# A change to a kernel

A Trainium2 kernel in raw Bass. Each change is traced through the code before it is run; then its result is given, and at the end why.

## The inputs

From the reference program:

~~~python
kernel_name = 'mk_audio_tower_d4_tok_aud1d256_r4_574c9d'
~~~

The reference program's inputs, by name, type and shape:

~~~text
x: float32 [64, 4000]
L0_attn_Wq: float32 [64, 64]
L0_attn_bq: float32 [64]
L0_attn_Wk: float32 [64, 64]
L0_attn_bk: float32 [64]
L0_attn_Wv: float32 [64, 64]
L0_attn_bv: float32 [64]
L0_attn_Wo: float32 [64, 64]
L0_attn_bo: float32 [64]
L0_ffn_Wr: float32 [64, 8]
L0_ffn_br: float32 [8]
L0_ffn_W1: float32 [8, 64, 128]
L0_ffn_b1: float32 [8, 128]
L0_ffn_W2: float32 [8, 128, 64]
L0_ffn_b2: float32 [8, 64]
L0_ffn_gamma: float32 [64]
L0_ffn_beta: float32 [64]
L1_attn_W_Q: float32 [64, 64]
L1_attn_W_K: float32 [64, 64]
L1_attn_W_V: float32 [64, 64]
L1_ffn_ln1_w: float32 [64]
L1_ffn_ln2_w: float32 [64]
L1_ffn_wq: float32 [64, 64]
L1_ffn_wk: float32 [32, 64]
L1_ffn_wv: float32 [32, 64]
L1_ffn_wo: float32 [64, 64]
L1_ffn_router_w: float32 [8, 64]
L1_ffn_w1: float32 [8, 170, 64]
L1_ffn_w2: float32 [8, 64, 170]
L1_ffn_w3: float32 [8, 170, 64]
L2_attn_W_embed: float32 [3, 192, 64]
L2_attn_b_embed: float32 [3, 192]
L2_attn_W_out: float32 [64, 192]
L2_attn_b_out: float32 [64]
L2_ffn_attention_mask: float32 [8, 1, 1, 1024]
L2_ffn_wr: float32 [64, 1]
L2_ffn_br: float32 [1]
L2_ffn_w1: float32 [64, 256]
L2_ffn_b1: float32 [256]
L2_ffn_w2: float32 [256, 64]
L2_ffn_b2: float32 [64]
L3_attn_Wqkv: float32 [64, 1536]
L3_attn_Wout: float32 [512, 64]
L3_attn_bout: float32 [64]
L3_ffn_gate_w: float32 [64, 8]
L3_ffn_gate_b: float32 [8]
L3_ffn_w1: float32 [8, 64, 256]
L3_ffn_b1: float32 [8, 256]
L3_ffn_w2: float32 [8, 256, 64]
L3_ffn_b2: float32 [8, 64]
~~~

## The kernel

This version passes the check below. Parts that the changes do not touch are left out, as marked.

~~~python
import itertools
import math
from contextlib import ExitStack
import numpy as np
import concourse.bass as bass
from concourse import mybir
F32 = mybir.dt.float32
BF16 = mybir.dt.bfloat16
ALU = mybir.AluOpType
ACT = mybir.ActivationFunctionType
AX = mybir.AxisListType
BATCH, SAMPLES = 64, 4000
C = 64
# ... lines 14 to 16 left out
OFF = T - PT
ROWS = (OFF, PT)
PAIRS = BATCH // 2
# ... lines 20 to 22 left out
TRANSPOSED = ("L2_attn_W_out",)
PER = {
    "att3.const_loaded": 5,
    "att3.yT_ready": 2,
    "att3.qk_ready": 5,
    "att3.qk_done": 5,
    "att0.const_loaded": 8,
    "att0.exp_ready": 4,
    "att0.kept": 2,
# ... lines 32 to 38 stand in the diff
    "att0.stored": 2,
    "att1.const_loaded": 11,
    "att1.exp_ready": 4,
    "att1.kept": 2,
    "att1.loaded": 2,
    "att1.m_done": 2,
    "att1.max_ready": 4,
    "att1.memset_done": 2,
    "att1.qm_ready": 2,
# ... lines 48 to 122 left out
class Program:
    def __init__(self, nc, block):
        self.nc, self.block = nc, block
        self.spare, self.taken, self.gates = [], [], {}
# ... lines 127 to 148 left out
    def one(self):
        self.fired += 1
        return self.sem, self.unit
    def after(self, i, k=None):
        k = self.per - 1 if k is None else k
        return self.sem, (i * self.per + (self.per + k + 2)) * self.unit
# ... lines 155 to 166 left out
    def one(self, u):
        self.fired += 1
        return self.sems[u], 16
    def after(self, n, u):
        return self.sems[u], (n - u) * (8 * self.per) + 16 * self.per + self.start
    def lagging(self, n, u):
        return self.sems[u], (n - u) * (8 * self.per) + 16
class Stage:
    def __init__(self, pr, name):
        self.pr, self.nc, self.name, self.events, self.ctx = pr, pr.nc, name, {}, ExitStack()
        self.before, self.used = pr.last.events if pr.last else {}, []
        self.side = pr.side = "left" if pr.side == "right" else "right"
        pr.last = self
# ... lines 180 to 191 left out
    def event(self, name, dma=False, bodies=1):
        s = self.events[name] = Event(self, name, 16 if dma else 1)
        s.loops = bodies
        return s
# ... lines 196 to 199 left out
    def sb(self, name, shape, dt=F32):
        return self.ctx.enter_context(self.nc.sbuf_tensor(f"{self.name}_{name}", shape, dt, side=self.side))
    def held(self, engine):
        gate = self.pr.gates.get(engine.engine)
        if gate is None:
            gate = self.pr.gates[engine.engine] = self.nc.alloc_semaphore(name=f"held_{len(self.pr.gates)}")
# ... lines 206 to 210 left out
        for _, run in itertools.groupby(enumerate(old), lambda x: x[1] - x[0]):
# ... lines 212 to 222 left out
def bc(ap, n):
    return bass.AP(ap.tensor, ap.offset, [list(x) for x in ap.ap] + [[0, n]])
def bcm(ap, at, n):
    a = [list(x) for x in ap.ap]
    return bass.AP(ap.tensor, ap.offset, a[:at] + [[0, n]] + a[at:])
def load_pair(sp, tile, dram, i, width=C):
    src = dram[bass.ds(i * 2, 2)]
    return [sp.dma_start(tile[:, t, :, :], bass.AP(src.tensor, src.offset + t * OFF * width,
                                                   [[width, PT], [T * width, 2], [1, width]]))
            for t in range(2)]
def store_pair(sp, dram, tile, i, width=C):
    dst = dram[bass.ds(i * 2, 2)]
    return [sp.dma_start(bass.AP(dst.tensor, dst.offset + t * OFF * width,
# ... lines 236 to 238 left out
    def __init__(self, st, rows, groups, bodies=1, name="norm"):
# ... lines 240 to 275 left out
def stage_tokenizer(pr, A, h):
# ... lines 277 to 281 left out
    COLS = PG * BATCH
# ... lines 283 to 285 left out
    with Stage(pr, "tok") as st:
        xs = st.sb("samples", [TAPS, AHEAD, PG, BATCH])
# ... lines 288 to 300 left out
        const_loaded = st.event("const_loaded", dma=True)
        loaded = [st.event(f"loaded{k}", dma=True, bodies=len(range(k, GROUPS, AHEAD))) for k in range(AHEAD)]
# ... lines 303 to 310 left out
        stored = [st.event(f"stored{c}", dma=True) for c in range(len(CHUNKS))]
# ... lines 312 to 316 left out
        block = pr.block
        def load(sp, s):
# ... lines 319 to 322 left out
            sp.dma_start(xs[:, k, :, :], bass.AP(src.tensor, src.offset, [[BATCH, TAPS], [32 * BATCH, PG],
                                                                         [1, BATCH]])).then_inc(
# ... lines 325 to 327 left out
        def store(sp, c):
            q = pairs(c)
            sp.wait_ge(*out_ready.after(c))
            for w2 in range(2):
                n = min(q.stop, Q - w2) - q.start
                dst = h[:, 2 * q.start + w2:2 * q.start + w2 + 1, :]
                sp.dma_start(bass.AP(dst.tensor, dst.offset, [[T * C, BATCH], [2 * C, n], [1, C]]),
                             out[w2 * BATCH:(w2 + 1) * BATCH, q.start:q.start + n, :]).then_inc(
                    *stored[c].one())
        @block.sync
        def _(sp):
            st.begin(sp)
# ... lines 340 to 344 left out
        def _(sp):
            load(sp, 0)
            for half in range(2):
                sp.dma_start(dft[half * 64:(half + 1) * 64, :], A["const_dft"][:, :]).then_inc(*const_loaded.one())
            for s in range(1, GROUPS):
                load(sp, s)
                for c in chunk_at(s, 9):
                    store(sp, c)
        @block.tensor
        def _(pe):
            pe.wait_ge(*st.begun())
            st.held(pe)
            for s in range(GROUPS + 1):
                if s < GROUPS:
# ... lines 359 to 361 left out
                    for q in range(PG):
                        ins = pe.matmul(pI[:, u, q * BATCH:(q + 1) * BATCH], wt[:, k, q, :], xs[:, k, q, :],
# ... lines 364 to 367 left out
                else:
# ... lines 369 to 371 left out
                    for q in range(PG):
                        for w2 in range(2):
                            r = slice(w2 * 64, (w2 + 1) * 64)
                            ins = pe.matmul(pM[r, u, q * 2 * NF:(q + 1) * 2 * NF],
                                            kw[r, u, q * BATCH:(q + 1) * BATCH], dft[r, :], start=True, stop=True)
# ... lines 377 to 416 left out
        def _(v):
# ... lines 418 to 423 left out
            for s in range(SLOTS):
# ... lines 425 to 457 left out
                for c in chunk_at(s, 6):
# ... lines 459 to 465 left out
                    mirror = bass.AP(lo.tensor, lo.offset + NF - 2,
# ... lines 467 to 471 left out
        def _(sp):
            for c in range(len(CHUNKS)):
                if CHUNKS[c][1] + 9 >= GROUPS:
                    store(sp, c)
            for c in range(len(CHUNKS)):
                sp.wait_ge(*stored[c].after(0))
# ... lines 478 to 487 left out
    def __init__(self, st, bodies, name="norm", rows=PT, groups=4, ways=1, about=True):
# ... lines 489 to 563 left out
def streamed(sp, ahead, keep, store, lead=4):
# ... lines 565 to 587 left out
def transpose_rows(pe, dst, src, ident):
    for b in range(2):
        for t in range(2):
            ins = pe.transpose(dst[:, b, t * OFF:t * OFF + ROWS[t]], src[0:ROWS[t], t, b, :],
                               ident[0:ROWS[t], 0:ROWS[t]])
    return ins
def const(sp, signal, dst, src):
    sp.dma_start(dst, src).then_inc(*signal.one())
def row(ap):
    return bass.AP(ap.tensor, ap.offset, [[0, 1]] + [list(x) for x in ap.ap])
def every_row(ap, rows):
    return bass.AP(ap.tensor, ap.offset, [[0, rows]] + [list(x) for x in ap.ap])
class Rank:
# ... lines 601 to 606 left out
    def select(self, v, i, w, sel, chain):
# ... lines 608 to 610 left out
        v.tensor_tensor(self.eq[:, :, :, :], other, own, ALU.is_equal).then_inc(*chain.one())
        v.wait_ge(*chain.latest(i))
        v.tensor_tensor(self.eq[:, :, :, :].rearrange("p g e f -> p g (e f)"),
                        self.eq[:, :, :, :].rearrange("p g e f -> p g (e f)"),
                        bcm(self.earlier[:, :], 1, self.g), ALU.mult).then_inc(*chain.one())
        v.wait_ge(*chain.latest(i))
        v.tensor_tensor(self.gt[:, :, :, :], self.gt[:, :, :, :], self.eq[:, :, :, :], ALU.add).then_inc(
            *chain.one())
        v.wait_ge(*chain.latest(i))
# ... lines 620 to 626 stand in the diff
    STEPS, PERIOD = 8, 4
    WAVES, ROUNDS = 12, 8
    with Stage(pr, "att0") as st:
        norm = HalfNorm(st, bodies=WAVES)
        tail = HalfNorm(st, bodies=WAVES, name="tail")
        F = st.sb("F", [PT, 2, 2, 2, C])
        X = st.sb("X", [PT, 2, 2, 2, C])
        xn = st.sb("xn", [PT, 2, 2, C])
        H1 = st.sb("H1", [PT, 2, 2, 2, C])
# ... lines 636 to 644 left out
        xT = st.sb("xT", [2 * C, 2, T])
        qT = st.sb("qT", [128, 2, 2, T])
        kT = st.sb("kT", [128, PERIOD, 2, T])
        qmT = st.sb("qmT", [128, 2, T])
        V = st.sb("V", [PT, 2, 2, 2 * H, 32])
        M = st.sb("M", [PT, 2, 2, H, 32])
        E = st.sb("E", [PT, 2, 2, 2, H, T])
        OT = st.sb("OT", [128, 2, T])
# ... lines 653 to 659 stand in the diff
        kept = st.transfers("kept", bodies=ROUNDS)
        stored = st.transfers("stored", bodies=ROUNDS)
        names = """xn_ready xT_done xT_ready qk_done k_ready v_done v_ready s_done max_ready m_done qm_ready
            st_done exp_ready o_done OT_ready turned den_ready ob_ready back oT_ready y_done biased h_ready mean_done
            mean_ready"""
# ... lines 665 to 671 stand in the diff
        def ahead(sp, n, u):
            sp.wait_ge(*norm.centered.lagging(n))
            st.held(sp)
            for ins in load_pair(sp, F[:, u, :, :, :], h, n):
                ins.then_inc(*loaded.one(u))
        def keep(sp, n, u):
            sp.wait_ge(*h_ready.lagging(n))
            st.held(sp)
# ... lines 680 to 687 left out
        def _(sp):
            st.begin(sp)
            const(sp, const_loaded, ident[:, :], A["const_ident"])
            const(sp, const_loaded, wq[:, :], A["att0_wq"])
            const(sp, const_loaded, wk[:, :], A["att0_wk"])
            const(sp, const_loaded, wv[:, :], A["att0_wv"])
            const(sp, const_loaded, wo[:, :], A["att0_wo"])
            const(sp, const_loaded, bqk[:, :], A["att0_bqk"])
            const(sp, const_loaded, bv[:, :], every_row(A["att0_bv"], PT))
            const(sp, const_loaded, bo[:, :], every_row(A["L0_attn_bo"], PT))
# ... lines 698 to 704 left out
        def _(sp):
            opened(sp, ahead, keep)
            streamed(sp, ahead, keep, store, 6)
# ... lines 708 to 737 left out
        def _(pe):
# ... lines 739 to 743 left out
            def project(w, n, u, at):
                for b in range(2):
                    r = slice(b * C, (b + 1) * C)
                    ins = pe.matmul(pQ[:, b, at:at + T], w[r, :], xT[r, u % 2, :], start=True, stop=True)
# ... lines 748 to 831 left out
            def post(n, u, step):
# ... lines 833 to 844 left out
                if step == 5:
# ... lines 846 to 848 left out
                    if since(n, 2):
                        pe.wait_ge(*mean_ready.after(n - 2))
# ... lines 851 to 883 left out
            def sums(n, u, step):
                if step == 1 and isinstance(n, int) and n == PAIRS - 1:
                    pe.wait_ge(*h_ready.after(n))
                    pe.wait_ge(*mean_ready.before(n))
# ... lines 888 to 890 left out
        def _(a):
# ... lines 892 to 921 left out
            def take(n):
                a.wait_ge(*mean_done.after(n))
                a.activation(mean[:, bass.ds(n * 2, 2)], pX[:, 256:258], ACT.Copy,
                             scale=1.0 / T).then_inc(*mean_ready.one())
# ... lines 926 to 1002 left out
                if step == 6:
                    tail.spread(v, n, 1e-5)
            waves(v, (pre, proj, front, main, post, ends, nothing), STEPS, PERIOD)
        yield
        @block.sync
        def _(sp):
            nearly(sp, keep, store)
        yield
        @block.sync
# ... lines 1012 to 1029 stand in the diff
        ones = st.sb("ones", [B, 128])
        z = st.sb("z", [B, E])
        s1 = st.sb("s1", [B, 1])
        p = st.sb("p", [B, E])
        ld = st.sb("load", [B, E])
        hot = st.sb("hot", [B, 3, E])
        sel = st.sb("sel", [B, E])
        pick = st.sb("pick", [B, 4, E])
        number = st.sb("number", [B, E])
        got = st.sb("got", [B, 4])
        spread = st.sb("spread", [B, 3, B])
        hotT = st.sb("hotT", [E, 3, B])
        rank = Rank(st, B, 1, 2)
        const_loaded = st.event("const_loaded", dma=True)
        memset_done = st.event("memset_done")
        logits = st.event("logits")
# ... lines 1046 to 1049 left out
        expd = st.event("expd")
        hot_ready = st.event("hot_ready")
        hot_turned = st.event("hot_turned")
        hotT_ready = st.event("hotT_ready")
        spread_ready = st.event("spread_ready")
        everywhere = st.event("everywhere")
        biases = st.event("biases")
        w = hot[:, 2, :]
        block, before = pr.block, st.before
# ... lines 1059 to 1066 stand in the diff
            const(sp, const_loaded, b1[:, :], A["ffn0_b1"])
            const(sp, const_loaded, b2[:, :], A["L0_ffn_b2"])
        yield
        yield
        pL = st.psum("pL", [B, 2, E])
# ... lines 1072 to 1080 stand in the diff
            st.held(pe)
            pe.wait_ge(*before["h_ready"].after(PAIRS - 1))
# ... lines 1083 to 1089 stand in the diff
            for k in range(3):
                ins = pe.transpose(pH[:, k, :], hot[:, k, :], ident[0:B, 0:B])
            ins.then_inc(*hot_turned.one())
            pe.wait_ge(*spread_ready.after(0))
            pe.matmul(pG[:, :, :].rearrange("p k b -> p (k b)"), ones[:, :],
                      spread[:, :, :].rearrange("p k b -> p (k b)"), start=True, stop=True).then_inc(
                *everywhere.one())
            pe.wait_ge(*hotT_ready.after(0))
            pe.matmul(pB[:, 0:2, :].rearrange("p k b -> p (k b)"), b1[:, :],
# ... lines 1099 to 1105 stand in the diff
            a.wait_ge(*st.begun())
            st.held(a)
            for k in range(3):
                a.wait_ge(*shifted.after(0, k))
                a.activation(z[:, :], z[:, :], ACT.Exp).then_inc(*expd.one())
        @block.vector
        def _(v):
            v.wait_ge(*st.begun())
            st.held(v)
            def link(ins):
                ins.then_inc(*vec.one())
                v.wait_ge(*vec.latest(0))
            def softmax(k, src, dst, sig):
                link(v.reduce_max(s1[:, :], src, AX.X))
                v.tensor_scalar(z[:, :], src, s1[:, 0:1], None, ALU.subtract).then_inc(*shifted.one())
                v.wait_ge(*expd.after(0, k))
                if k == 2:
                    link(v.tensor_tensor(z[:, :], z[:, :], sel[:, :], ALU.mult))
                link(v.reduce_sum(s1[:, :], z[:, :], AX.X))
# ... lines 1125 to 1132 stand in the diff
            link(v.tensor_scalar(ld[:, :], pL[:, 1, :], float(T), None, ALU.mult))
            link(v.reciprocal(ld[:, :], ld[:, :]))
            link(v.tensor_scalar(ld[:, :], ld[:, :], capacity, 1.0, ALU.mult, ALU.min))
            link(v.tensor_tensor(p[:, :], p[:, :], ld[:, :], ALU.mult))
            softmax(1, p[:, :], w, vec)
            v.wait_ge(*const_loaded.after(0))
            link(rank.select(v, 0, w.rearrange("p (g e) -> p g e", g=1),
                             sel[:, :].rearrange("p (g e) -> p g e", g=1), vec))
            softmax(2, w, w, vec)
# ... lines 1142 to 1145 left out
            for r in range(2):
                v.tensor_tensor(pick[:, r, :], hot[:, r, :], w, ALU.mult)
                ins = v.tensor_tensor(pick[:, 2 + r, :], hot[:, r, :], number[:, :], ALU.mult)
            link(ins)
            link(v.reduce_sum(got[:, :], pick[:, :, :], AX.X))
            link(v.scalar_tensor_tensor(got[:, 2:3], got[:, 2:3], float(E), got[:, 3:4], ALU.mult, ALU.add))
            v.tensor_tensor(spread[:, :, :], bcm(ident[0:B, 0:B], 1, 3), bc(got[:, 0:3], B), ALU.mult).then_inc(
                *spread_ready.one())
# ... lines 1154 to 1165 stand in the diff
def stage_ffn0(pr, A, h, extra, gates, chosen):
    E, F = EXPERTS, 128
    STEPS, PERIOD, WAVES = 4, 8, 16
    with Stage(pr, "ffn0") as st:
        norm = HalfNorm(st, bodies=WAVES)
        Fi = st.sb("F", [PT, PERIOD, 2, 2, C])
        xn = st.sb("xn", [PT, 4, 2, 2, C])
        H1 = st.sb("H1", [PT, 2, 2, 2, C])
# ... lines 1174 to 1190 left out
        const_loaded = st.event("const_loaded", dma=True)
# ... lines 1192 to 1202 left out
        block, before = pr.block, st.before
# ... lines 1204 to 1211 left out
        def weights_of(sp, n, u):
# ... lines 1213 to 1217 left out
            for b in range(2):
                e = sp.value_load(chosen[0:1, bass.ds(n * 2 + b, 1)], min_val=0, max_val=E * E - 1)
                sp.dma_start(W[:, u, b, :], A["ffn0_pairs"][bass.ds(e, 1)].rearrange(
# ... lines 1221 to 1234 left out
        def _(sp):
            st.begin(sp)
            for n in range(2):
                ahead(sp, n, n)
            const(sp, const_loaded, ident[:, :], A["const_ident"])
            const(sp, const_loaded, gamma[:, :], every_row(A["L0_ffn_gamma"], PT))
            const(sp, const_loaded, beta[:, :], every_row(A["L0_ffn_beta"], PT))
# ... lines 1242 to 1248 left out
        def _(sp):
            sp.wait_ge(*before["vec"].after(0))
            for i in range(6):
                slot(sp, i, i % PERIOD)
            with sp.Fori(0, 3) as j:
                for v in range(PERIOD):
                    slot(sp, j * PERIOD + (6 + v), (6 + v) % PERIOD)
            for i in range(30, PAIRS + 1):
                slot(sp, i, i % PERIOD)
        @block.gpsimd
        def _(g):
# ... lines 1260 to 1275 left out
            def main(n, u, step):
                if step == 0:
# ... lines 1278 to 1281 left out
                    g.tensor_tensor(w2[:, u % 2, :, :, :],
                                    W[:, u % 2, :, 2 * F:2 * F + 2 * C].rearrange("p b (k c) -> p b k c", k=2),
                                    bc(gates[:, bass.ds(n, 1), :, :].rearrange("p o b k -> p (o b) k"), C),
# ... lines 1285 to 1379 left out
        def _(v):
# ... lines 1381 to 1391 left out
            def proj(n, u, step):
                if step == 2:
                    if since(n, 2):
                        v.wait_ge(*yT_ready.after(n - 2))
                    v.tensor_copy(own[:, u % 2, :], extra[:, bass.ds(n, 1), :].rearrange(
# ... lines 1397 to 1437 left out
        def _(sp):
            for i in range(PAIRS + 1, PAIRS + 3):
                slot(sp, i, i % PERIOD)
        yield
        @block.sync
        def _(sp):
            for i in range(PAIRS + 3, PAIRS + 5):
                slot(sp, i, i % PERIOD)
            for n in (PAIRS - 2, PAIRS - 1):
                sp.wait_ge(*stored.after(n, n % 2))
LOW = T + PT
def stage_retention1(pr, A, h):
    STEPS, WAVES, ROUNDS = 4, 6, 8
    with Stage(pr, "ret1") as st:
# ... lines 1452 to 1465 left out
        const_loaded = st.event("const_loaded", dma=True)
# ... lines 1467 to 1475 left out
        block, before = pr.block, st.before
# ... lines 1477 to 1492 left out
        def _(sp):
            st.begin(sp)
            cl = const_loaded
            const(sp, cl, ident[:, :], A["const_ident"])
            const(sp, cl, w[:, :, :], A["ret1_w"].rearrange("c (k f) -> c k f", k=5))
            for b in range(2):
                const(sp, cl, cs[b * C:(b + 1) * C, :, :], A["const_rope64"].rearrange("s c t -> c s t"))
            const(sp, cl, decay[:, :], A["const_decay"])
        yield
        @block.sync
        def _(sp):
            sp.wait_ge(*before["stored"].after(0, 0))
            sp.wait_ge(*before["stored"].after(1, 1))
            opened(sp, ahead, keep)
# ... lines 1507 to 1513 left out
        def _(sp):
            streamed(sp, ahead, keep, store, 5)
# ... lines 1516 to 1539 left out
        def _(pe):
# ... lines 1541 to 1570 left out
            def main(n, u, step):
                if step == 0:
# ... lines 1573 to 1575 left out
                    for t in range(2):
                        for b in range(2):
                            r = slice(b * C, (b + 1) * C)
                            out, at = ((slice(0, T), 0), (slice(T, LOW), OFF))[t]
                            ins = pe.matmul(pS[:, b, out], qkT[r, 1, at:at + PT], qkT[r, 0, at:T], start=True,
# ... lines 1581 to 1652 left out
        def _(sp):
            nearly(sp, keep, store)
        yield
        @block.sync
        def _(sp):
            closed(sp, store, stored)
def stage_attention1(pr, A, h, hx_dram, flatT_dram, mix_dram):
# ... lines 1660 to 1662 left out
    E = EXPERTS
    STEPS, PERIOD, WAVES = 8, 4, 12
    with Stage(pr, "att1") as st:
# ... lines 1666 to 1679 left out
        wr = st.sb("wr", [2 * C, 2 * E])
        ln = st.sb("ln", [2 * C, 2])
        cs = st.sb("cos_sin", [128, 2, T])
        ones = st.sb("ones", [128, 1])
# ... lines 1684 to 1693 left out
        of = st.sb("of", [PT, 4 * H, D])
# ... lines 1695 to 1707 left out
        const_loaded = st.event("const_loaded", dma=True)
# ... lines 1709 to 1724 left out
        block, before = pr.block, st.before
# ... lines 1726 to 1735 left out
        def store(sp, n, u):
# ... lines 1737 to 1742 left out
            sp.dma_start(flatT_dram[bass.ds(n, 1), :, :].rearrange("o c t -> (o c) t"),
                         flT[:, u, :]).then_inc(*handed_on.one(u))
        def store_mix(sp, n, u):
            sp.wait_ge(*mixT_ready.after(n))
            st.held(sp)
            sp.dma_start(mix_dram[bass.ds(n * 2, 2), :, :].rearrange("b e t -> (b e) t"),
                         mixT[:, u, :]).then_inc(*mix_stored.one(u))
        @block.sync
        def _(sp):
            st.begin(sp)
            cl = const_loaded
            const(sp, cl, ident[:, :], A["const_ident"])
            const(sp, cl, cs[:, :, :], A["const_rope16"].rearrange("s c t -> c s t"))
            const(sp, cl, mask[:, 0, :], A["const_maskQ"])
            const(sp, cl, mask[:, 1, :], A["const_maskK"])
            const(sp, cl, wqk[:, :, :], A["att1_wqk"].rearrange("c (k f) -> c k f", k=4))
            const(sp, cl, wv[:, :], A["att1_wv"])
            const(sp, cl, wo[:, :], A["att1_wo"])
            const(sp, cl, wr[:, :], A["att1_wr"])
            const(sp, cl, ln[:, :], A["att1_ln"])
            const(sp, cl, ones[:, :], A["att1_ones"])
            const(sp, cl, ties[:, :], every_row(A["const_ties"], PT))
        yield
        @block.sync
        def _(sp):
            sp.wait_ge(*before["stored"].after(0, 0))
            sp.wait_ge(*before["stored"].after(1, 1))
            for n in range(2):
                ahead(sp, n, n)
                keep(sp, n, n)
# ... lines 1773 to 1846 left out
        def _(pe):
# ... lines 1848 to 1852 left out
            def turned_rows(dst, src):
                for t in range(2):
                    ins = pe.transpose(dst[:, t * OFF:t * OFF + ROWS[t]], src[0:ROWS[t], t, :],
# ... lines 1856 to 2018 left out
            def last(n, u, step):
                if step == 1:
# ... lines 2021 to 2024 left out
                    for t in range(2):
                        ins = pe.matmul(pX[0:PT, t * 2 * E:(t + 1) * 2 * E], flT[:, u % 2, t * OFF:t * OFF + PT],
                                        wr[:, :], start=True, stop=True)
# ... lines 2028 to 2093 left out
        def _(v):
# ... lines 2095 to 2110 left out
            def rotate(n, k):
# ... lines 2112 to 2115 left out
                else:
                    v.wait_ge(*k_ready.before(n))
                    v.scalar_tensor_tensor(turn[:, k, 0, :, :], pQ[:, :, 0:T], ones[:, 0:1],
# ... lines 2119 to 2200 left out
        def _(sp):
            for n in (PAIRS - 4, PAIRS - 3):
                store(sp, n, n % 2)
                keep(sp, n + 2, n % 2)
                store_mix(sp, n - 2, n % 2)
        yield
        @block.sync
        def _(sp):
            for n in (PAIRS - 2, PAIRS - 1):
                store(sp, n, n % 2)
                store_mix(sp, n - 2, n % 2)
            for n in (PAIRS - 2, PAIRS - 1):
                store_mix(sp, n, n % 2)
            for n in (PAIRS - 2, PAIRS - 1):
                sp.wait_ge(*stored.after(n, n % 2))
                sp.wait_ge(*handed_on.after(n, n % 2))
                sp.wait_ge(*mix_stored.after(n, n % 2))
# ... lines 2218 to 2232 left out
        self.st = st
# ... lines 2234 to 2258 left out
def stage_experts1(pr, A, h, hx_dram, flatT_dram, mix_dram):
    E, NCH = EXPERTS, 12
    with Stage(pr, "moe1") as st:
# ... lines 2262 to 2273 left out
        const_loaded = st.event("const_loaded", dma=True)
# ... lines 2275 to 2285 left out
        block, before = pr.block, st.before
        def load_x(sp, n, u):
            sp.wait_ge(*gate_done.lagging(n))
            st.held(sp)
            src = flatT_dram[bass.ds(n, 1), :, :]
            own = mix_dram[bass.ds(n * 2, 2), :, :]
            sp.dma_start(x[:, u, :], src.rearrange("o c t -> (o c) t")).then_inc(*x_loaded.one(u))
            for b in range(2):
                rows = slice(b * C, (b + 1) * C)
                sp.dma_start(share[rows, u, :, :].rearrange("c e t -> c (e t)"),
                             bass.AP(own.tensor, own.offset + b * E * T, [[0, C], [1, E * T]])
# ... lines 2297 to 2308 left out
        def _(sp):
            st.begin(sp)
            for half in range(2):
                rows = slice(half * C, (half + 1) * C)
                const(sp, const_loaded, w1[rows, :, :], A["w1_chunks"].rearrange("c (n f) -> c n f", f=128))
                const(sp, const_loaded, w3[rows, :, :], A["w3_chunks"].rearrange("c (n f) -> c n f", f=128))
            const(sp, const_loaded, w2[:, :, :], A["w2_chunks"].rearrange("(n p) c -> p n c", p=128))
            const(sp, const_loaded, ident[:, :], A["const_ident"])
        yield
        @block.sync
        def _(sp):
            sp.wait_ge(*before["stored"].after(0, 0))
            sp.wait_ge(*before["stored"].after(1, 1))
            sp.wait_ge(*before["handed_on"].after(0, 0))
            sp.wait_ge(*before["handed_on"].after(1, 1))
            sp.wait_ge(*before["mix_stored"].after(0, 0))
            sp.wait_ge(*before["mix_stored"].after(1, 1))
            for n in range(2):
                load_x(sp, n, n)
                load_h(sp, n, n)
# ... lines 2329 to 2333 left out
        def _(sp):
            with sp.Fori(0, PAIRS // 2 - 2) as j:
                for u in range(2):
                    n = j * 2 + u
                    load_x(sp, n + 2, u)
                    store(sp, n, u)
                    load_h(sp, n + 2, u)
        @block.gpsimd
        def _(g):
            g.wait_ge(*st.begun())
            st.held(g)
            def front(n, u):
                g.wait_ge(*x_loaded.after(n, u))
                g.wait_ge(*gate_done.lagging(n))
                st.held(g)
                g.tensor_tensor(xe[:, u, :, :], share[:, u, :, :], bcm(x[:, u, :], 1, E), ALU.mult).then_inc(
                    *xe_ready.one())
            def main(n, u, ahead):
                ahead()
            pipelined(g, front, main)
# ... lines 2354 to 2410 left out
        def _(a):
            a.wait_ge(*st.begun())
            st.held(a)
            def front(n, u, k):
                a.wait_ge(*gate_done.after(n, k))
                a.activation(sl[:, k % 3, :, :], pH[:, k % 3, :, 0:T], ACT.Silu).then_inc(*silu_ready.one())
            def main(n, u, ahead):
                for step in range(NCH):
                    ahead(step)
                    if step == 6:
                        a.wait_ge(*y_done.after(n))
                        a.activation(yT[:, :], pY[:, 0:T], ACT.Copy).then_inc(*yT_ready.one())
            pipelined(a, front, main, steps=NCH)
# ... lines 2424 to 2444 left out
        def _(sp):
            for n in (PAIRS - 4, PAIRS - 3):
                load_x(sp, n + 2, n % 2)
                store(sp, n, n % 2)
                load_h(sp, n + 2, n % 2)
        yield
        @block.sync
        def _(sp):
            for n in (PAIRS - 2, PAIRS - 1):
                store(sp, n, n % 2)
            for n in (PAIRS - 2, PAIRS - 1):
                sp.wait_ge(*stored.after(n, n % 2))
def stage_attention2(pr, A, h):
# ... lines 2458 to 2463 left out
    with Stage(pr, "att2") as st:
# ... lines 2465 to 2487 left out
        const_loaded = st.event("const_loaded", dma=True)
# ... lines 2489 to 2500 left out
        def parts(dram, n):
            d = dram[bass.ds(n * 2, 2)]
            return [(j, r, bass.AP(d.tensor, d.offset + (j * TH + r.start) * C,
                                   [[C, r.stop - r.start], [T * C, 2], [1, C]]))
                    for j in range(HEADS) for r in (slice(0, EVEN), slice(EVEN, TH))]
        block, before = pr.block, st.before
# ... lines 2507 to 2511 left out
        def store(sp, n, u):
            sp.wait_ge(*h_ready.after(n))
            st.held(sp)
            for j, r, dst in parts(h, n):
                sp.dma_start(dst, H1[r, u, j, :, :]).then_inc(*stored.one(u))
        @block.sync
        def _(sp):
            st.begin(sp)
            cl = const_loaded
            const(sp, cl, ident[:, :], A["const_ident"])
            const(sp, cl, we[:, :, :, :], A["L2_attn_W_embed"].rearrange("n (k w) c -> w n k c", k=2))
            const(sp, cl, be[:, :, :], A["att2_be"].rearrange("w (n k) -> w n k", k=2))
            const(sp, cl, wo[:, :, :], A["L2_attn_W_outT"].rearrange("(k w) c -> w k c", k=2))
            const(sp, cl, bo[:, :], every_row(A["L2_attn_b_out"], TH))
        yield
        @block.sync
        def _(sp):
            sp.wait_ge(*before["stored"].after(0, 0))
            sp.wait_ge(*before["stored"].after(1, 1))
            for n in range(2):
                ahead(sp, n, n)
# ... lines 2533 to 2540 left out
        def _(sp):
            for n in range(2, 6):
                ahead(sp, n, n % 2)
            with sp.Fori(0, (PAIRS - 6) // 2) as j:
                for u in range(2):
                    n = j * 2 + u
                    ahead(sp, n + 6, u)
                    store(sp, n, u)
            for n in range(PAIRS - 6, PAIRS - 4):
                store(sp, n, n % 2)
# ... lines 2551 to 2580 left out
        def _(pe):
# ... lines 2582 to 2585 left out
            for hd in range(HEADS):
                for b in range(2):
                    r = slice(b * C, (b + 1) * C)
                    at = slice(hd * C, (hd + 1) * C)
                    for k in range(2):
                        w = we[:, hd, k, :]
                        first, last = k == 0, k == 1
                        pe.matmul(pX[r, at], w, w, start=first, stop=last)
                    for k in range(2):
                        w = we[:, hd, k, :]
                        first, last = k == 0, k == 1
                        pe.matmul(pA[r, at], w, wo[:, k, :], start=first, stop=last)
# ... lines 2598 to 2643 left out
            def ends(n, u, step):
# ... lines 2645 to 2651 left out
                if step == 3:
# ... lines 2653 to 2656 left out
                    for b in range(2):
                        for hd in range(HEADS):
                            g = b * HEADS + hd
                            at = (2 * hd + b) * C
                            ins = pe.matmul(pO[:, at:at + C], PTr[:, g * TH:(g + 1) * TH],
# ... lines 2662 to 2759 left out
        def _(sp):
            for n in (PAIRS - 4, PAIRS - 3):
                store(sp, n, n % 2)
        yield
        @block.sync
        def _(sp):
            closed(sp, store, stored)
def stage_depths2(pr, A, h):
    F, KEEP = 256, int(0.5 * T) - 1
    STEPS, WAVES, ROUNDS = 5, 6, 8
    with Stage(pr, "mod2") as st:
# ... lines 2771 to 2780 left out
        wr = st.sb("wr", [2 * C, PT])
        br = st.sb("br", [PT, 1])
# ... lines 2783 to 2795 left out
        const_loaded = st.event("const_loaded", dma=True)
# ... lines 2797 to 2805 left out
        block, before = pr.block, st.before
# ... lines 2807 to 2822 left out
        def _(sp):
            st.begin(sp)
            cl = const_loaded
            const(sp, cl, ident[:, :], A["const_ident"])
            for b in range(2):
                r = slice(b * C, (b + 1) * C)
                const(sp, cl, w1[r, :], A["L2_ffn_w1"])
                const(sp, cl, wr[r, :], A["wr_wide"])
            const(sp, cl, b1[:, :], A["mod2_b1"])
            const(sp, cl, w2[:, :, :], A["L2_ffn_w2"].rearrange("(k f) c -> f k c", k=2))
            const(sp, cl, b2[:, :], A["mod2_b2"])
            const(sp, cl, br[:, :], every_row(A["mod2_br"], PT))
            const(sp, cl, ties[:, :, :], A["const_order"])
        yield
        @block.sync
        def _(sp):
            sp.wait_ge(*before["stored"].after(0, 0))
            sp.wait_ge(*before["stored"].after(1, 1))
            opened(sp, ahead, keep)
# ... lines 2842 to 2849 left out
        def _(sp):
            streamed(sp, ahead, keep, store, 5)
# ... lines 2852 to 2883 left out
        def _(pe):
# ... lines 2885 to 2899 left out
            def proj(n, u, step):
                if step == 2:
# ... lines 2902 to 2905 left out
                    for b in range(2):
                        r = slice(b * C, (b + 1) * C)
                        ins = pe.matmul(pW[:, b, 0:T], wr[r, :], xT[r, :], start=True, stop=True)
# ... lines 2909 to 2944 left out
        def _(a):
# ... lines 2946 to 2956 left out
            def proj(n, u, step):
                if step == 2:
# ... lines 2959 to 2962 left out
                    a.activation(W[:, u, :, :], pW[:, :, 0:T], ACT.Identity, bias=br[:, 0:1]).then_inc(
# ... lines 2964 to 3021 left out
        def _(sp):
            nearly(sp, keep, store)
        yield
        @block.sync
        def _(sp):
            closed(sp, store, stored)
def stage_attention3(pr, A, h):
# ... lines 3029 to 3034 left out
    with Stage(pr, "att3") as st:
# ... lines 3036 to 3059 left out
        Z = st.sb("Z", [PT, 2, 2, 2, T])
# ... lines 3061 to 3065 left out
        const_loaded = st.event("const_loaded", dma=True)
# ... lines 3067 to 3082 left out
        block, before = pr.block, st.before
# ... lines 3084 to 3099 left out
        def _(sp):
            st.begin(sp)
            cl = const_loaded
            const(sp, cl, ident[:, :], A["const_ident"])
            const(sp, cl, wo[:, :, :], A["L3_attn_Wout"].rearrange("(k n) c -> n k c", k=HP))
            const(sp, cl, wT[:, :, :, :], A["att3_WT"].rearrange("(p k n) c -> n p k c", p=3, k=HP))
            const(sp, cl, bo[0:C, :], A["L3_attn_bout"].rearrange("(c o) -> c o", o=1))
            const(sp, cl, diag[:, :, :], A["const_self"])
        yield
        @block.sync
        def _(sp):
            sp.wait_ge(*before["stored"].after(0, 0))
            sp.wait_ge(*before["stored"].after(1, 1))
            opened(sp, ahead, keep)
# ... lines 3114 to 3120 left out
        def _(sp):
            streamed(sp, ahead, keep, store, 4)
# ... lines 3123 to 3156 left out
        def _(pe):
# ... lines 3158 to 3161 left out
            for hp in range(HP):
                at = slice(hp * C, (hp + 1) * C)
                for b in range(2):
                    o = slice(b * C, (b + 1) * C)
                    for c in range(2):
                        r = slice(c * D, (c + 1) * D)
                        pe.matmul(pQ[o, c, at], wT[r, 0, hp, :], wT[r, 1, hp, :], start=True, stop=True)
                    for c, bank in ((0, pX), (1, pO)):
                        r = slice(c * D, (c + 1) * D)
                        ins = pe.matmul(bank[o, at], wT[r, 2, hp, :], wo[r, hp, :], start=True, stop=True)
# ... lines 3172 to 3358 left out
        def _(v):
# ... lines 3360 to 3372 left out
            for c, bank in ((0, pX), (1, pO)):
                at = slice(c * C, (c + 1) * C)
                v.tensor_scalar(wqk[:, :].rearrange("p (k n) -> p k n", k=HP)[:, :, at],
                                pQ[:, c, 0:HP * C].rearrange("p (k n) -> p k n", k=HP), SCALE, None, ALU.mult)
                ins = v.tensor_copy(wvo[:, :].rearrange("p (k n) -> p k n", k=HP)[:, :, at],
# ... lines 3378 to 3459 left out
        def _(sp):
            nearly(sp, keep, store)
        yield
        @block.sync
        def _(sp):
            closed(sp, store, stored)
def stage_switch3(pr, A, h, mix_dram, out):
    E, F = EXPERTS, 256
    NCH = E * 2
    ROOM = max(1, math.ceil(1.25 * BATCH * T / E))
# ... lines 3470 to 3472 left out
    with Stage(pr, "sw3") as st:
# ... lines 3474 to 3504 left out
        Z = st.sb("Z", [2 * C, 2, T])
        acc = st.sb("acc", [2 * C, 2, T])
        ok = st.sb("ok", [2 * C, T])
        const_loaded = st.event("const_loaded", dma=True)
# ... lines 3509 to 3522 left out
        block, before = pr.block, st.before
# ... lines 3524 to 3533 left out
        def spread(sp, n, u):
            own = mix_dram[bass.ds(n * 2, 2), :, :]
# ... lines 3536 to 3542 left out
            for b in range(2):
                sp.dma_start(share[b * C:(b + 1) * C, u, :, :].rearrange("c e t -> c (e t)"),
                             bass.AP(own.tensor, own.offset + b * E * T, [[0, C], [1, E * T]])
# ... lines 3546 to 3552 left out
        def _(sp):
            st.begin(sp)
            cl = const_loaded
            const(sp, cl, ident[:, :], A["const_ident"])
            for b in range(2):
                const(sp, cl, w1[b * C:(b + 1) * C, :, :], A["L3_ffn_w1T"].rearrange("c (n f) -> c n f", f=128))
            const(sp, cl, b1[:, :], A["b1_columns"])
            const(sp, cl, w2[:, :, :], A["L3_ffn_w2"].rearrange("e (k f) c -> f (e k) c", k=2))
            const(sp, cl, b2[:, :], A["sw3_b2"])
            const(sp, cl, wg[:, :], A["sw3_wg"])
            const(sp, cl, bg[:, :], every_row(A["sw3_bg"], PT))
            const(sp, cl, upto_f[:, :], A["const_upto"])
            const(sp, cl, first[:, :], every_row(A["const_first"], PT))
        yield
        @block.sync
        def _(sp):
            sp.wait_ge(*before["stored"].after(0, 0))
            sp.wait_ge(*before["stored"].after(1, 1))
            for n in range(2):
                ahead(sp, n, n % 2)
# ... lines 3573 to 3640 left out
        def _(pe):
# ... lines 3642 to 3646 left out
            def gate(n, u, x):
# ... lines 3648 to 3659 left out
                if s == 1:
                    pe.wait_ge(*xT_ready.after(n))
                    st.held(pe)
                    for t in range(2):
                        at = slice(t * 2 * E, (t + 1) * 2 * E)
                        ins = pe.matmul(pX[0:PT, at], xT[:, u, t * OFF:t * OFF + PT], wg[:, :], start=True,
# ... lines 3666 to 3763 left out
        def _(v):
# ... lines 3765 to 3782 left out
            def gate(n, u, x):
# ... lines 3784 to 3786 left out
                if s == 1:
                    logits = pX[0:PT, 0:4 * E].rearrange("p (g e) -> p g e", g=4)
                    v.wait_ge(*l_done.after(n))
                    v.tensor_tensor(raw[:, :, :], logits, bcm(bg[:, :], 1, 4), ALU.add).then_inc(*l_raw.one())
# ... lines 3791 to 3827 left out
            def shared(n, u, e):
# ... lines 3829 to 3833 left out
                dst = Z[:, e % 2, :] if e else acc[:, u % 2, :]
                v.scalar_tensor_tensor(dst, pY[:, e % 2, 0:T], b2[:, e:e + 1], share[:, u % 2, e, :], ALU.add,
# ... lines 3836 to 3873 left out
        def _(sp):
            for n in (PAIRS - 2, PAIRS - 1):
                sp.wait_ge(*stored.after(n, n % 2))
def joined(stages):
    last = iter(())
    for stage in stages:
        next(stage)
        next(last, None)
        next(stage)
        next(last, None)
        next(stage)
        last = stage
    for _ in range(2):
# ... lines 3887 to 3899 stand in the diff
                      stage_router0(pr, A, mean, extra, gates, chosen), stage_ffn0(pr, A, h, extra, gates, chosen),
                      stage_retention1(pr, A, h), stage_attention1(pr, A, h, hx, flatT, mix),
                      stage_experts1(pr, A, h, hx, flatT, mix), stage_attention2(pr, A, h), stage_depths2(pr, A, h),
                      stage_attention3(pr, A, h), stage_switch3(pr, A, h, mix, out))
            joined(stages)
    nc.clear_and_free_semaphores(pr.taken + [pr.begun] + list(pr.gates.values()))
    nc.all_engine_barrier()
    if MISCOUNTED:
        raise ValueError(f"events per iteration differ from PER: {MISCOUNTED}")
# ... lines 3909 to 3985 left out
def kernel(**inputs):
# ... lines 3987 to 4055 left out
    A = {k[3:]: nc.dram_tensor(k, a.shape, _mybir.dt.from_np(a.dtype), kind="ExternalInput").ap()
         for k, a in arrays.items()}
    out = nc.dram_tensor("out", (BATCH, T, C), F32, kind="ExternalOutput").ap()
# ... lines 4059 to 4061 left out
~~~

## The check

Each version is built for the chip and then run in the instruction-level simulator with its race detector on. The run must end, and the outputs must be finite and agree with the reference within bounds. A version can fail by a data race, a semaphore race, a deadlock, NaN or inf, wrong values, a read of memory that it has not written, or a refusal by the build. The simulator fills memory that was never written with NaN and refuses most reads of bytes that still belong to an earlier tile.

## Change 1, to the kernel above

~~~diff
--- before.py
+++ after.py
@@ -32,7 +32,6 @@
     "att0.loaded": 2,
     "att0.m_done": 2,
     "att0.max_ready": 4,
-    "att0.mean_stored": 2,
     "att0.qm_ready": 2,
     "att0.s_done": 4,
     "att0.st_done": 4,
@@ -620,7 +619,7 @@
         v.reduce_sum(self.rank[:, :, :], self.gt[:, :, :, :], AX.X).then_inc(*chain.one())
         v.wait_ge(*chain.latest(i))
         return v.tensor_scalar(sel, self.rank[:, :, :], float(self.k), None, ALU.is_lt)
-def stage_attention0(pr, A, h, mean_dram):
+def stage_attention0(pr, A, h, mean):
     H, D = 4, 16
     DV = D + 1
     ROOM = 128 // H
@@ -653,7 +652,6 @@
         rden = st.sb("rden", [PT, 4 * H])
         ob = st.sb("ob", [PT, 4 * H, D], BF16)
         oT = st.sb("oT", [2 * C, T])
-        mean = st.sb("mean", [2 * C, 2 * PAIRS])
         const_loaded = st.event("const_loaded", dma=True)
         memset_done = st.event("memset_done")
         loaded = st.transfers("loaded", bodies=ROUNDS)
@@ -665,7 +663,6 @@
         (xn_ready, xT_done, xT_ready, qk_done, k_ready, v_done, v_ready, s_done, max_ready, m_done, qm_ready,
          st_done, exp_ready, o_done, OT_ready, turned, den_ready, ob_ready, back, oT_ready, y_done, biased, h_ready,
          mean_done, mean_ready) = (st.event(x, bodies=WAVES) for x in names.split())
-        mean_stored = st.event("mean_stored", dma=True)
         def nothing(n, u, step):
             pass
         block, before = pr.block, st.before
@@ -1012,18 +1009,12 @@
         def _(sp):
             closed(sp, store, stored)
             sp.wait_ge(*mean_ready.after(PAIRS - 1))
-            for b in range(2):
-                dst = mean_dram[:, b:b + 1]
-                sp.dma_start(bass.AP(dst.tensor, dst.offset, [[BATCH, C], [2, PAIRS]]),
-                             mean[b * C:(b + 1) * C, :].rearrange("c (n k) -> c n k", k=2)[:, :, b],
-                             allow_slow_non_contiguous=True).then_inc(*mean_stored.one())
-            sp.wait_ge(*mean_stored.after(0))
-def stage_router0(pr, A, mean_dram, extra, gates, chosen):
+def stage_router0(pr, A, mean, extra, gates, chosen):
     capacity = float(math.ceil(BATCH * T * 1.25 / EXPERTS))
     E, B, F = EXPERTS, BATCH, 128
     with Stage(pr, "route") as st:
-        mT = st.sb("mean", [C + 1, B])
-        wr = st.sb("wr", [C + 1, E])
+        wr = st.sb("wr", [2 * C, E])
+        br = st.sb("br", [1, E])
         ident = st.sb("ident", [128, 128])
         b1 = st.sb("b1", [E, F])
         b2 = st.sb("b2", [E, C])
@@ -1059,8 +1050,9 @@
         @block.sync
         def _(sp):
             st.begin(sp)
-            const(sp, const_loaded, wr[0:C, :], A["L0_ffn_Wr"])
-            const(sp, const_loaded, wr[C:C + 1, :], row(A["L0_ffn_br"]))
+            for b in range(2):
+                const(sp, const_loaded, wr[b * C:(b + 1) * C, :], A["L0_ffn_Wr"])
+            const(sp, const_loaded, br[:, :], row(A["L0_ffn_br"]))
             const(sp, const_loaded, rank.earlier[:, :], every_row(A["const_earlier"], B))
             const(sp, const_loaded, number[:, :], every_row(A["const_number"], B))
             const(sp, const_loaded, ident[:, :], A["const_ident"])
@@ -1072,9 +1064,6 @@
         pG = st.psum("pG", [128, 3, B])
         pH = st.psum("pH", [E, 3, B])
         pB = st.psum("pB", [128, 3, B])
-        @block.sync
-        def _(sp):
-            const(sp, const_loaded, mT[0:C, :], mean_dram[:, :])
         @block.tensor
         def _(pe):
             pe.wait_ge(*st.begun())
@@ -1083,7 +1072,12 @@
             pe.wait_ge(*before["mean_ready"].after(PAIRS - 1))
             pe.wait_ge(*const_loaded.after(0))
             pe.wait_ge(*memset_done.after(0))
-            pe.matmul(pL[:, 0, :], mT[:, :], wr[:, :], start=True, stop=True).then_inc(*logits.one())
+            for b in range(2):
+                r, at = slice(b * C, (b + 1) * C), slice(b * PAIRS, (b + 1) * PAIRS)
+                pe.matmul(pL[at, 0, :], mean[r, :].rearrange("c (n k) -> c n k", k=2)[:, :, b], wr[r, :], start=True,
+                          stop=False)
+                ins = pe.matmul(pL[at, 0, :], ones[0:1, 0:PAIRS], br[:, :], start=False, stop=True)
+            ins.then_inc(*logits.one())
             pe.wait_ge(*probs.after(0))
             pe.matmul(pL[:, 1, :], ones[:, 0:B], p[:, :], start=True, stop=True).then_inc(*loads.one())
             pe.wait_ge(*hot_ready.after(0))
@@ -1099,7 +1093,7 @@
                       hotT[:, 0:2, :].rearrange("p k b -> p (k b)"), start=True, stop=True)
             for b in range(2):
                 ins = pe.matmul(pB[b * C:(b + 1) * C, 2, 0:PAIRS], b2[:, :],
-                                hotT[:, 2, :].rearrange("p (n b) -> p b n", b=2)[:, b, :], start=True, stop=True)
+                                hotT[:, 2, :].rearrange("p (b n) -> p b n", b=2)[:, b, :], start=True, stop=True)
             ins.then_inc(*biases.one())
         @block.scalar
         def _(a):
@@ -1125,8 +1119,7 @@
                 link(v.reciprocal(s1[:, :], s1[:, :]))
                 v.tensor_scalar(dst, z[:, :], s1[:, 0:1], None, ALU.mult).then_inc(*sig.one())
                 v.wait_ge(*sig.latest(0))
-            v.memset(ones[:, :], 1.0)
-            v.memset(mT[C:C + 1, :], 1.0).then_inc(*memset_done.one())
+            v.memset(ones[:, :], 1.0).then_inc(*memset_done.one())
             v.wait_ge(*logits.after(0))
             softmax(0, pL[:, 0, :], p[:, :], probs)
             v.wait_ge(*loads.after(0))
@@ -1154,12 +1147,13 @@
             v.wait_ge(*hot_turned.after(0))
             v.tensor_copy(hotT[:, :, :], pH[:, :, :]).then_inc(*hotT_ready.one())
             v.wait_ge(*everywhere.after(0))
-            v.tensor_copy(gates[:, :, :, :], pG[:, 0:2, :].rearrange("p k (n b) -> p n b k", b=2))
-            v.tensor_copy(chosen[0:1, :], pG[0:1, 2, :])
+            v.tensor_copy(gates[:, :, :, :], pG[:, 0:2, :].rearrange("p k (b n) -> p n b k", b=2))
+            v.tensor_copy(chosen[0:1, :].rearrange("p (n b) -> p b n", b=2),
+                          pG[0:1, 2, :].rearrange("p (b n) -> p b n", b=2))
             v.wait_ge(*biases.after(0))
             for b in range(2):
                 v.tensor_copy(extra[:, :, 2 * b:2 * b + 2],
-                              pB[:, 0:2, :].rearrange("p k (n b) -> p n b k", b=2)[:, :, b, :])
+                              pB[:, 0:2, :].rearrange("p k (b n) -> p n b k", b=2)[:, :, b, :])
             link(v.tensor_copy(extra[:, :, 4], pB[:, 2, 0:PAIRS]))
         yield
         yield
@@ -3887,13 +3881,13 @@
         next(last, None)
 def build(nc, A, out):
     h = nc.dram_tensor("h_stream", [BATCH, T, C], F32, kind="Internal").ap()
-    mean = nc.dram_tensor("token_mean", [C, BATCH], F32, kind="Internal").ap()
     hx = nc.dram_tensor("stream_attended1", [BATCH, T, C], F32, kind="Internal").ap()
     flatT = nc.dram_tensor("normed1", [PAIRS, 2 * C, T], F32, kind="Internal").ap()
     mix = nc.dram_tensor("mixing1", [BATCH, EXPERTS, T], F32, kind="Internal").ap()
     with (nc.sbuf_tensor("ffn0_extra", [128, PAIRS, 5], F32) as extra,
           nc.sbuf_tensor("ffn0_gates", [128, PAIRS, 2, 2], F32) as gates,
-          nc.sbuf_tensor("ffn0_chosen", [1, BATCH], mybir.dt.int32) as chosen):
+          nc.sbuf_tensor("ffn0_chosen", [1, BATCH], mybir.dt.int32) as chosen,
+          nc.sbuf_tensor("token_mean", [2 * C, BATCH], F32) as mean):
         with nc.Block() as block:
             pr = Program(nc, block)
             stages = (stage_tokenizer(pr, A, h), stage_attention0(pr, A, h, mean),
~~~

### Trace

1. The hunks in order.
- `PER` loses `"att0.mean_stored": 2`.
- `stage_attention0` takes `mean` in place of `mean_dram`, and its own `mean` tile and the `mean_stored` event go.
- The end of that stage loses two DMA stores and the `mean_stored` wait.
- `stage_router0` takes `mean`. `mT` goes, `wr` becomes `[2 * C, E]`, and `br` `[1, E]` is new.
- The router constants load `wr` twice and `br` once. The late `mT` load goes.
- On PE, one logits matmul becomes four into `pL[at, 0, :]`. The index of `hotT[:, 2, :]` turns from `(n b)` to `(b n)`.
- On Vector the memset of `mT` goes and its increment moves to `ones`. The `gates`, `chosen` and `extra` copies turn to `(b n)`.
- `build` swaps the DRAM `token_mean` for an SBUF tensor of the same name, `[128, 64]` F32.

2. Removed event. The only printed increments of `mean_stored` were the two stores, and its only wait was `sp.wait_ge(*mean_stored.after(0))`. All three go with the `PER` entry, so no waiter is left without a setter. `sp.wait_ge(*mean_ready.after(PAIRS - 1))` stays and is still fed by `take`.

3. Who writes `mean` before the router reads it? `take(n)` runs `a.activation(mean[:, bass.ds(n * 2, 2)], pX[:, 256:258], ...)` with `.then_inc(*mean_ready.one())`. Pair 0 writes columns 0:2, pair 16 writes 32:34, pair 31 writes 62:64, on all 128 partitions. The name resolves to the parameter, which is now the SBUF tensor from `build`. The PE waits `before["mean_ready"].after(PAIRS - 1)` before its first matmul. The increment rides on the activation itself, and ScalarE is strict FIFO, so pair 31's completion covers all 64 columns. No other printed line writes `mean`, and the tensor lives in `build`'s `with` for the whole program, so no later tile takes its bytes.

4. Constant count. The old router issued `wr[0:C]`, `wr[C:C+1]`, `earlier`, `number`, `ident`, `b1`, `b2`, and later `mT`: 8 transfers, or 128 semaphore units. The new one issues two for `wr`, one for `br`, then `earlier`, `number`, `ident`, `b1`, `b2`: 8 again. The total that `const_loaded.after(0)` needs is unchanged. Both halves of `wr` (rows 0:64 and 64:128) and `br` are covered before the PE passes that wait.

5. Memset count. Previously two memsets carried one increment, on the second. Now `v.memset(ones[:, :], 1.0).then_inc(*memset_done.one())` carries that one increment. The PE reads `ones[0:1, 0:PAIRS]` after `memset_done.after(0)`. `mT` has no remaining printed reader.

6. Shapes of the new matmuls, with C = 64, BATCH = 64, PAIRS = 32.
- b = 0: lhsT is `mean[0:64]` viewed `c n k`, k = 0, so 64 partitions by 32 elements at step 2. The moving operand is `wr[0:64, :]`, giving `[32, E]` into `pL[0:32, 0, :]`.
- Its bias: lhsT `ones[0:1, 0:32]`, moving `br[0:1, :]`, output `[32, E]`.
- b = 1: `mean[64:128]` with k = 1, `wr[64:128]`, output `pL[32:64, 0, :]`, then the bias.
The operand pairs share start partitions (0/0, 64/64, 0/0), and the outputs start at 0 and 32. The step of 2 is along the free dimension, and dim 0 steps one row. Output is fp32 to PSUM. These fit the rules of the Trainium skill's TensorE page on tile positions at 0/32/64/96.

7. Does the second `start=True` destroy the first group? By the skill's PSUM page, the clear covers the bank times the 32-partition quadrants written. Group b = 0 writes quadrant 0 and b = 1 writes quadrant 1. Besides, group 0 has already added its bias when group 1 starts. Each bias matmul finds its bits set by the matmul before it and adds. The later `pL[:, 1, :]` matmul clears bits but not data, and nothing accumulates on slot 0 afterwards.

8. Can the two writes of group 1 collide? The mean matmul uses array rows 64:128 and the bias matmul uses row 0, both into quadrant 1 of pL's bank. The PSUM page warns that different row tiles must not access one bank at once, and its measured collision is for tiles "of one tiling mode". Here K = 64 and K = 1 would give row tiles of different sizes, a case that page does not measure. No semaphore stands between them. The skill does state that MATMULs start and complete in program order and PSUM writes land in issue order, so the accumulation order is settled. Simultaneous access on silicon is not excluded by that. This stays a real but unproven risk; it is the weakest place in the change. In group 0 both matmuls include array row group 0, so that pair is not on disjoint rows.

9. Logits completion. Only the last bias matmul increments `logits`, and matmuls complete in program order, so Vector's `logits.after(0)` covers all four writes.

10. Is the row permutation carried everywhere? Row j = b*32 + n of `pL` now holds batch 2n + b. The old store put `mean[b*C:, n, k=b]` at DRAM column 2n + b, so the same values are chosen. Softmax, rank selection and `got` work per row. The load, `ones[:, 0:B]` by `p`, sums all 64 rows, so order matters only in rounding. `spread` uses the identity, so column j of `pG` is row j's value.
- `gates`: column b*32 + n goes to `[n, b, k]`. For n = 5, b = 1, column 37 goes to `gates[:, 5, 1, :]`, batch 11.
- `chosen` is viewed `p b n` from `(n b)`, so column 37 lands at 2*5 + 1 = 11, which `chosen[0:1, bass.ds(n * 2 + b, 1)]` reads. Column 63 lands at 63 and column 31 at 62.
- `extra[:, :, 2b:2b+2]` takes `p n b k` at b, from column b*32 + n.
- `pB[.., 2, 0:PAIRS]` takes `hotT` columns b*32 to b*32 + 31, n ascending.
All four consumers agree. Lines 1142 to 1145 are left out and nothing is rested on them.

11. Vector access patterns. The `gates` source has free steps n = 1, b = 32, k = 64; before they were n = 2, b = 1, k = 64. The number of dims is equal. The `chosen` copy has matching `[1, 2, 32]` shapes on both sides, with PSUM read only and an SBUF int32 destination as before.

12. Ordering lost with the DMAs. The removed blocks moved only the mean. `closed(sp, store, stored)` remains ahead of the later sync segments in `joined`, and the yields are unchanged, so h reads in `ffn0` keep their place on the queue. The declaration of the DRAM `token_mean` is gone from `build`, so reusing the name gives no clash.

13. Space. The global tensor takes 64 * 4 = 256 bytes a partition from every stage, and att0 gives the same 256 back. The growth is small and stage totals cannot be formed from the printed lines.

14. Weighing. Counts, producers, shapes and the permutation close. The riskiest new access is `pL[32:64, 0, :]` written from array rows 64:128 and then row 0. The in-order landing of matmul writes closes its data order, while the row-tile bank warning leaves a small residue for a bank conflict. The forecast is a pass, with the bank conflict as the likeliest alternative.

Verdict before the run: it passes the check (chance of passing: 82 in 100).

### Result

The version passed the check.

## Why change 1 passed

A near version failed with a semaphore race:

~~~text
SemaphoreRace: SP (I-4331) clears semaphore 140:att0_tail_total from 34 to 0 but is not ordered after these increments of it, which may then land after it:
  DVE (I-4149) (incremented it to 34)
~~~

From that version to this one:

~~~diff
--- before.py
+++ after.py
@@ -1009,4 +1009,5 @@
         def _(sp):
             closed(sp, store, stored)
+            sp.wait_ge(*mean_ready.after(PAIRS - 1))
 def stage_router0(pr, A, mean, extra, gates, chosen):
     capacity = float(math.ceil(BATCH * T * 1.25 / EXPERTS))
~~~

It holds because the SP queue still waits for the end of attention 0's compute before that stage's semaphores are cleared. With the mean kept in SBUF, the two stores and `sp.wait_ge(*mean_stored.after(0))` are gone, and no store of the mean on SP needs `mean_ready` any more. The line that stays after `closed(sp, store, stored)` is `sp.wait_ge(*mean_ready.after(PAIRS - 1))`.

The near version lacks only that line. Its message says SP (I-4331) clears `att0_tail_total` from 34 to 0 without being ordered after the DVE increment (I-4149) that took it to 34. So the waits left on SP, `closed` included, do not cover that last Vector increment. Waiting for the last `mean_ready`, which ScalarE increments in `take` after `mean_done`, does. Likely the chain runs from the tail's Vector work through the PE sums to `take`; its middle lines are left out.

The rule comes from the message: a clear must be ordered after every earlier increment of the semaphore it clears.

For the data, the PE's own `pe.wait_ge(*before["mean_ready"].after(PAIRS - 1))` orders its reads of `mean` after `take`, and `gates`, `chosen`, `extra` and the bias matmul all use the `(b n)` order.

The trace in hindsight. The forecast was right, but the deciding risk was not traced. Step 2 notes that the `mean_ready` wait "stays and is still fed by `take`", without asking what it protects; step 12 says "The removed blocks moved only the mean" and checks the order of h and the reuse of the name `token_mean`. That is true of the data, but the removed lines also ended in `sp.wait_ge(*mean_stored.after(0))`, and the step does not ask what SP's waits there order besides data: the near run shows that the `mean_ready` wait also orders the clearing of `att0_tail_total`. Step 14 named `pL` the riskiest place instead. The pass shows that the simulator reports no conflict for step 8's bank doubt; for the chip that doubt stays open (not run). The data steps 3 to 7 and 10 recount correctly.

To carry over. When a change removes a transfer and its wait at the end of a stage, check whether the waits left on the queue that clears the stage's semaphores still follow every last increment, even where no data needs them.
